# A change to a kernel

A Trainium2 kernel in raw Bass. Each change is traced through the code before it is run; then its result is given, and at the end why.

## The inputs

From the reference program:

~~~python
kernel_name = 'mk_pixart_resid_d1_seqx_r4_e6dc56'
~~~

The reference program's inputs, by name, type and shape:

~~~text
x: float32 [4, 512, 256]
cond_1024: float32 [4, 256]
ctx_1024: float32 [4, 512, 256]
mask_BxS_bf0: bool [4, 512]
mask_BxS2_bf0: bool [4, 512]
L0_xcond_n1_w: float32 [6, 512, 256]
L0_xcond_n1_b: float32 [6, 512]
L0_xcond_n2_w: float32 [6, 512, 256]
L0_xcond_n2_b: float32 [6, 512]
L0_xcond_n3_w: float32 [6, 512, 256]
L0_xcond_n3_b: float32 [6, 512]
L0_xcond_qkv_w: float32 [6, 768, 256]
L0_xcond_so_w: float32 [6, 256, 256]
L0_xcond_cq_w: float32 [6, 256, 256]
L0_xcond_ck_w: float32 [6, 256, 256]
L0_xcond_cv_w: float32 [6, 256, 256]
L0_xcond_co_w: float32 [6, 256, 256]
L0_xcond_f1_w: float32 [6, 1024, 256]
L0_xcond_f1_b: float32 [6, 1024]
L0_xcond_f2_w: float32 [6, 256, 1024]
L0_xcond_f2_b: float32 [6, 256]
L0_ffn_router_w: float32 [256, 8]
L0_ffn_router_b: float32 [8]
L0_ffn_w1: float32 [8, 256, 512]
L0_ffn_b1: float32 [8, 512]
L0_ffn_w2: float32 [8, 512, 256]
L0_ffn_b2: float32 [8, 256]
~~~

## The kernel

This version passes the check below. Parts that the changes do not touch are left out, as marked.

~~~python
from contextlib import ExitStack
import numpy as np
import concourse.bass as bass
from concourse import mybir
F32, BF16, U8, U32 = mybir.dt.float32, mybir.dt.bfloat16, mybir.dt.uint8, mybir.dt.uint32
ALU, ACT, AX = mybir.AluOpType, mybir.ActivationFunctionType, mybir.AxisListType.X
NL, D, H, DFF, HD = 6, 256, 16, 1024, 16
B, S = 4, 512
T = B * S
NE, FE, CAP = 8, 512, 640
P = 128
KD = D // P
TT = S // P
NT = T // P
CT = CAP // P
NJ = 2 * B
EPS = 1e-5
ROW = D + 4
PAD_DMAS = NE + 1
RING2 = 2
# ... lines 21 to 43 stand in the diff
K_PARTS = (0, 1, 0, 2, 1, 0)
NPROD = len(Q_PARTS)
HALF = 64
BLOCK = NPROD // 2 * HD
FIRST_ROWS = BLOCK + 1
# ... lines 49 to 56 stand in the diff
    def __init__(self):
        self.layer = 0
    def at(self, count, per_layer):
        return count + self.layer * per_layer
    def jobs(self, k, per_job):
        return self.at(k * per_job, NJ * per_job)
def is_cross(k):
    return k % NJ >= B
def head_of(g, i):
    return H // 2 * (i // 2) + 2 * g + i % 2
def first_rows(e):
    return HALF * e
def second_rows(e):
    return HALF * (1 - e)
def run_slots(eng, place, head0, slot):
    head0()
    slot(0, p2=False, p1=True, tail=False, head=True)
    slot(1, p2=True, p1=True, tail=False, head=True)
    with eng.Fori(0, NL - 1) as layer:
        place.layer = layer
        for k in range(2, 2 + NJ):
            slot(k, p2=True, p1=True, tail=True, head=True)
    place.layer = NL - 2
    for k in range(2 + NJ, 2 * NJ):
        slot(k, p2=True, p1=True, tail=True, head=k + 1 < 2 * NJ)
    slot(2 * NJ, p2=True, p1=False, tail=True, head=False)
    slot(2 * NJ + 1, p2=False, p1=False, tail=True, head=False)
def build(nc, a, out):
    with ExitStack() as top:
        sb = lambda name, shape, dt=F32: top.enter_context(nc.sbuf_tensor(name, shape, dt))
# ... lines 87 to 90 left out
        eps = sb("eps", [P, 1])
        maskrow = sb("maskrow", [2 * B, S], BF16)
# ... lines 93 to 95 left out
        with ExitStack() as attention:
            stack = lambda name: attention.enter_context(nc.sbuf_tensor(name, [P, H, S], BF16))
            qs = [stack(f"qstack{i}") for i in range(2)]
# ... lines 99 to 104 left out
def prepare(nc, a, x, mod, ident, identb, eps, maskrow, qs, ks, condT, nb):
    with ExitStack() as ctx:
        sb = lambda name, shape, dt=F32: ctx.enter_context(nc.sbuf_tensor(name, shape, dt))
        sem = lambda name: ctx.enter_context(nc.semaphore(name))
# ... lines 109 to 117 left out
        ps = ctx.enter_context(nc.psum_tensor("pps", [P, 2, 512], F32))
# ... lines 119 to 133 left out
        def _(sp):
            for i in range(NT // TT):
                tiles = slice(TT * i, TT * (i + 1))
                sp.dma_start(x[:, tiles, :], a["x"].rearrange("(t p) d -> p t d", p=P)[:, tiles, :]).then_inc(s_x[i], 16)
# ... lines 138 to 145 left out
        def _(pool):
# ... lines 147 to 149 left out
            pool.memset(eps[:, :], EPS).then_inc(s_const, 1)
# ... lines 151 to 156 left out
            for i in range(2):
                for e in range(2):
                    heads = slice(8 * e, 8 * e + 8)
                    first, second = first_rows(e) + 32, second_rows(e) + 32
                    pool.memset(pairs_of(qs[i][first:first + 32, heads, :]), TWO_ONES).then_inc(s_rows, 1)
                    pool.memset(pairs_of(qs[i][second:second + 32, heads, :]), 0.0).then_inc(s_rows, 1)
                    pool.memset(pairs_of(ks[i][first:first + 32, heads, :]), 0.0).then_inc(s_rows, 1)
                    pool.memset(pairs_of(ks[i][second:second + 32, heads, :]), TWO_ONES).then_inc(s_rows, 1)
# ... lines 165 to 180 left out
        def _(act):
# ... lines 182 to 184 left out
            nc.scalar.activation(lnv[:, :], mv[:, :, 1], ACT.Ln, bias=eps[:, 0:1]).then_inc(s_rs, 1)
# ... lines 186 to 188 left out
            nc.scalar.activation(gb[:, :], ps[:, 0, :], ACT.Copy).then_inc(s_gbc, 1)
        @blk.vector
        def _(dve):
# ... lines 192 to 207 left out
            nc.vector.tensor_scalar(ve[:, :], mv[:, :, 1], EPS, None, ALU.add).then_inc(s_rs, 1)
            dve.wait_ge(s_rs, 3)
            link(nc.vector.scalar_tensor_tensor(t1[:, :], y0[:, :], -0.5, y0[:, :], ALU.mult, ALU.mult))
            link(nc.vector.tensor_tensor(t1[:, :], t1[:, :], ve[:, :], ALU.mult))
            link(nc.vector.scalar_tensor_tensor(y0[:, :], t1[:, :], 1.5, y0[:, :], ALU.add, ALU.mult))
            for t in range(NT):
                ins = nc.vector.tensor_scalar(x[:, t, :], x[:, t, :], mv[:, t, 0:1], y0[:, t:t + 1],
                                              ALU.subtract, ALU.mult)
# ... lines 216 to 218 left out
            link(nc.vector.tensor_scalar(maskrow[:, :], mask8[:, :].bitcast(U8), MASKED, None, ALU.mult))
# ... lines 220 to 223 left out
def modulation(nc, mod, nb, bank, g, m):
    w = min(4, 3 * NL - 4 * g)
    src = bank[:, m * P:m * P + 32 * w].rearrange("p (j c) -> p j c", j=w)[:, :, 0:B]
    return nc.vector.scalar_tensor_tensor(mod[:, 4 * g:4 * g + w, m, :], src, 1.0 if m < 2 else 0.0,
                                          nb[:, 4 * g:4 * g + w, m:m + 1].to_broadcast([P, w, B]), ALU.add, ALU.add)
def layers(nc, a, x, mod, ident, identb, eps, maskrow, rows, acc, s_pad, qs, ks, condT, nb):
    with ExitStack() as ctx:
        sb = lambda name, shape, dt=F32: ctx.enter_context(nc.sbuf_tensor(name, shape, dt))
        sem = lambda name: ctx.enter_context(nc.semaphore(name))
# ... lines 233 to 238 left out
        parts = [sb(f"parts{w}", [P, 2, KD, S], BF16) for w in range(2)]
        low = sb("low", [P, KD, S], BF16)
        ropep = sb("ropep", [P, 4, S])
        rot = sb("rot", [P, KD, S])
        prob = sb("prob", [P, 8, S])
        v = [sb(f"v{b}", [P, TT, VROW]) for b in range(2)]
# ... lines 245 to 255 stand in the diff
        nw2 = [wide(wf1[:, :, :], 2), wide(wf2[:, :, :], 2)]
        nw4 = wcross[:, :, :, :].rearrange("p a k o -> p (a k o)").rearrange("p (i k o) -> p i k o", i=2, k=KD)
        norm_weights = {1: [nw1[:, i] for i in range(4)], 2: [nw2[i // 2][:, i % 2] for i in range(4)],
                        3: [nw2[i // 2][:, i % 2] for i in range(4)], 4: [nw4[:, i] for i in range(2)]}
        cos = sb("cos", [P, S])
        sin = sb("sin", [P, S])
        negmax = sb("negmax", [P, 2, TT, H // 2])
# ... lines 263 to 275 stand in the diff
        ps2 = psum("ps2", RING2)
        psv = psum("psv", 1)
        side = psum("side", 1)
# ... lines 279 to 286 left out
        s_mload = [sem(f"shift_loaded{i}") for i in range(2)]
        s_nw = [sem(f"norm_weights_loaded{g}") for g in range(5)]
        s_vones = sem("v_ones_set")
        s_p1full = sem("scores_ready")
        s_p1free = sem("scores_reduced")
        s_p2full = sem("shifted_ready")
# ... lines 293 to 298 stand in the diff
        s_var = sem("variance_ready")
        s_ln = sem("log_ready")
        s_guess = sem("rstd_guess_ready")
        s_xnat = sem("normed_ready")
        s_rot = sem("rope_done")
        s_hi = sem("high_part_ready")
        s_r1 = sem("high_residual_ready")
        s_mid = sem("mid_part_ready")
# ... lines 307 to 312 stand in the diff
        SECOND_DMAS = 16 * 4
        PART_DMAS = 16 * NPROD
# ... lines 315 to 330 stand in the diff
            tail, head = k >= 2, k + 1 < 2 * NJ
            places = places_of(k)
            plan = {i: [] for i in range(2 * SLOT_UNITS)}
            for g, (at, at_T) in NORM_WEIGHTS.get(k, {}).items():
                plan[at].append(("G", g))
                plan[at_T].append(("GT", g))
            if k == -1:
                plan[0] = [(w, c) for w in ("HT", "HQ", "HK") for c in range(2)]
                return plan
            def put(*names):
                for name in names:
# ... lines 342 to 348 stand in the diff
                put("HT", "HQ", "HK")
            if p2:
                plan[places["M"][1]].append(("M", 1))
            if p1:
                plan[places["M"][0]].append(("M", 0))
            if is_ffn(k):
                put("LT", "F1", "F2")
            return plan
        number, start = {}, {}
        for k in range(-1, 2 * NJ + 2):
# ... lines 359 to 362 left out
        assert start[2 + NJ] - start[2] == CHUNKS_PER_LAYER
        def wait_filled(eng, place, k, what, c):
            eng.wait_ge(s_full, place.at(number[(k, what, c)] + 1, CHUNKS_PER_LAYER))
        def wait_read(eng, place, k, what, c):
            eng.wait_ge(s_read, place.at(number[(k, what, c)] + 1, CHUNKS_PER_LAYER))
        def cross_before(j):
# ... lines 369 to 374 stand in the diff
            if what == "LT":
                j = k - 2
                return 3 * (j // NJ) + 2, j % B
            j = k + 1
            return 3 * (j // NJ) + (1 if is_cross(j) else 0), j % B
        @blk.sync
        def _(sp):
            place = Place()
            def at_layer(name, k):
                layer = place.layer + k // NJ
# ... lines 385 to 389 left out
            def load_cross_ffn(k):
                for i in range(4):
                    sp.dma_start(wcross[:, i, :, :], at_layer("wcross", k)[:, i].rearrange("l (k p) o -> p (l k) o", p=P)).then_inc(s_wcross, 16)
                sp.dma_start(wf1[:, :, :], at_layer("f1T", k).rearrange("l (k p) o -> p (l k) o", p=P)).then_inc(s_wffn, 16)
# ... lines 394 to 405 stand in the diff
                    for hf in range(2):
                        sp.wait_ge(s_first[hf], place.jobs(j, FIRST_DMAS))
                        sp.wait_ge(s_second[hf], place.jobs(j, SECOND_DMAS))
                sp.wait_ge((s_hi, s_mid, s_low)[part], place.jobs(j, 2) + w + 1)
# ... lines 410 to 413 left out
            def load_first(j, hf):
                if j >= 2:
                    sp.wait_ge(s_p2full, place.jobs(j - 2, 64) + 32 * (hf + 1))
                row = j % NJ
                for e in range(2):
                    at = first_rows(e)
                    heads = slice(8 * e + 4 * hf, 8 * e + 4 * hf + 4)
                    for w, stack in enumerate((qs, ks)):
                        sp.dma_start(stack[j % 2][at:at + BLOCK, heads, :],
                                     bounce[w][0:NPROD // 2].rearrange("r (c h) n -> (r c) h n", h=H)[:, heads, :]).then_inc(s_first[hf], 16)
                    sp.dma_start(ks[j % 2][at + BLOCK:at + BLOCK + 1, heads, :],
                                 maskrow[row:row + 1, None, :].to_broadcast([1, 4, S])).then_inc(s_first[hf], 16)
            def load_second(j, hf):
                for e in range(2):
                    at = second_rows(e)
                    heads = slice(8 * e + 4 * hf, 8 * e + 4 * hf + 4)
                    for w, stack in enumerate((qs, ks)):
                        sp.dma_start(stack[j % 2][at:at + BLOCK, heads, :],
                                     bounce[w][NPROD // 2:NPROD].rearrange("r (c h) n -> (r c) h n", h=H)[:, heads, :]).then_inc(s_second[hf], 16)
            def write_and_load(j):
# ... lines 434 to 438 left out
                for w in range(2):
                    sp.wait_ge(s_bounce[w], place.jobs(j + 1, PART_DMAS))
# ... lines 441 to 452 left out
            def slot(k, p2, p1, tail, head):
                side_done = place.at(start[k], CHUNKS_PER_LAYER)
                for g in NORM_WEIGHTS.get(k, {}):
# ... lines 456 to 461 stand in the diff
                if head and is_cross(k + 1):
                    wait_filled(sp, place, k, "HV", 1)
                    b = (k + 1) % B
                    sp.dma_start(ctxT[:, :, :], a["ctxT"].rearrange("(k p) n -> p k n", p=P)[:, :, b * S:(b + 1) * S]).then_inc(s_ctx, 16)
                if k % NJ == 6 and k < NJ:
# ... lines 467 to 477 stand in the diff
                e = k - NJ - 2
                if 0 <= e < NE:
                    sp.dma_start(rows[e * CAP:(e + 1) * CAP, :], a["empty"]).then_inc(s_pad, 16)
                if e == 0:
                    sp.dma_start(acc[T:T + CAP, :], a["empty"][:, 0:D]).then_inc(s_pad, 16)
            run_slots(sp, place, head0, slot)
# ... lines 484 to 489 stand in the diff
                if j or w:
                    pool.wait_ge(s_mid, done)
                    pool.wait_ge(s_low, done)
                nc.gpsimd.tensor_tensor(rot[:, 0, :], ropep[:, 0, :], ropep[:, 1, :], ALU.subtract).then_inc(s_rot, 1)
                nc.gpsimd.tensor_tensor(rot[:, 1, :], ropep[:, 2, :], ropep[:, 3, :], ALU.add).then_inc(s_rot, 1)
# ... lines 495 to 497 left out
                if w == 1:
                    pool.wait_ge(s_bounce[0], place.jobs(j + 1, PART_DMAS))
                elif j:
                    pool.wait_ge(s_bounce[1], place.jobs(j, PART_DMAS))
                nc.gpsimd.tensor_tensor(low[:, :, :], rot[:, :, :], parts[w][:, 1, :, :], ALU.subtract).then_inc(s_low, 1)
# ... lines 503 to 509 stand in the diff
                if tail and is_cross(k - 2):
                    j = k - 2
                    tiles = slice(TT * (j % B), TT * (j % B + 1))
                    pool.wait_ge(s_xnat, norms(place, k, "LT", 1))
# ... lines 514 to 519 stand in the diff
            place = Place()
            def begin(k, what, c):
                n = number[(k, what, c)]
                if n >= 1:
                    pe.wait_ge(s_read, place.at(n, CHUNKS_PER_LAYER))
                return side[:, 0, :]
            def transposes(bank, tiles):
                for i, tile in enumerate(tiles):
                    tr = nc.tensor.transpose(bank[:, i * P:(i + 1) * P], tile, ident[:, :])
                tr.then_inc(s_full, 1)
            def project_T(bank, w, act_T, m):
                for k in range(KD):
                    mm = nc.tensor.matmul(bank, w[:, k, m * P:(m + 1) * P], act_T[:, k, :], start=(k == 0), stop=(k == KD - 1))
                mm.then_inc(s_full, 1)
            def project(bank, w, act_T, t0, nk):
                for i in range(2):
                    t = t0 + i
                    for k in range(nk):
                        mm = nc.tensor.matmul(bank[:, i * D:(i + 1) * D], act_T[:, k, t * P:(t + 1) * P], w[:, k, :],
# ... lines 539 to 557 stand in the diff
                    if c == 0:
                        pe.wait_ge(s_xnat, norms(place, k, what, 1))
                    transposes(begin(k, what, c), [xnat[:, t, c * P:(c + 1) * P] for t in range(TT)])
                elif what in ("HQ", "HK", "HV"):
                    j = k if what == "HV" else k + 1
                    i = ("HQ", "HK", "HV").index(what)
                    if i == 0 and c == 0:
                        wait_read(pe, place, k, "HT", 0)
                        wait_read(pe, place, k, "HT", 1)
                        pe.wait_ge(s_wcross if is_cross(j) else s_wself, place.at(64 * (j // NJ + 1), 64))
# ... lines 568 to 571 left out
                    if i < 2:
                        project_T(begin(k, what, c), w, src, c)
                    else:
                        project(begin(k, what, c), w, src, 2 * c, KD)
                elif what == "G":
                    pe.wait_ge(s_nw[c], 16 * len(norm_weights[c]))
                    bank = begin(k, what, c)
                    for kk in range(KD):
                        for i in range(4):
                            weights = norm_weights[c][min(i, len(norm_weights[c]) - 1)]
                            mm = nc.tensor.matmul(bank[32 * i:32 * i + 32, :], condT[:, kk, :], weights[:, kk, :],
                                                  start=(kk == 0), stop=(kk == KD - 1))
                    mm.then_inc(s_full, 1)
                elif what == "GT":
                    wait_read(pe, place, k, "G", c)
                    transposes(begin(k, what, c), [gb[:, m * P:(m + 1) * P] for m in range(4)])
                elif what == "M":
                    j = k - 1 if c == 1 else k
                    pe.wait_ge(s_mpart, place.jobs(j, 2) + c + 1)
                    bank = begin(k, what, c)
                    for t in range(TT):
                        mm = nc.tensor.matmul(bank[0:16, t * P:(t + 1) * P], mpart[:, c, t, :, :, :].rearrange("p e a b -> p (e a b)"),
                                              identb[:, :], start=True, stop=True)
                    mm.then_inc(s_full, 1)
                elif what == "F1":
                    th, cc = divmod(c, 4)
                    if c == 0:
                        wait_read(pe, place, k, "LT", 0)
                        wait_read(pe, place, k, "LT", 1)
                        pe.wait_ge(s_wffn, place.at(64 * ((k - 2) // NJ + 1), 64))
                    bank = begin(k, what, c)
# ... lines 603 to 608 left out
                    mm.then_inc(s_full, 1)
                elif what == "F2":
# ... lines 611 to 613 left out
                    bank = begin(k, what, c)
                    for f in range(FT):
                        mm = nc.tensor.matmul(bank[:, 0:D], hT[th][:, f, t * P:(t + 1) * P], wf2[:, f, :], start=(f == 0), stop=(f == FT - 1))
                    mm.then_inc(s_full, 1)
            def pass2(j, u, i):
                g, kt = divmod(u, TT)
                q, kk = qs[j % 2], ks[j % 2]
                if u % 8 == 0 and i == 0:
                    pe.wait_ge(s_second[u // 8], place.jobs(j + 1, SECOND_DMAS))
                    pe.wait_ge(s_mload[u // 8], place.jobs(j + 1, 32))
                h, n = head_of(g, i), 4 * u + i
                if j > 0 or n >= RING2:
                    pe.wait_ge(s_prob, place.jobs(j, 64) + n - 1)
                nc.tensor.matmul(ps2[:, n % RING2, :], kk[0:ROWS, h, kt * P:(kt + 1) * P], q[0:ROWS, h, :],
                                 start=True, stop=True).then_inc(s_p2full, 1)
            def pv(j, u):
                g, kt = divmod(u, TT)
                if kt == 0 and (j > 0 or u > 0):
                    pe.wait_ge(s_os, place.jobs(j, 4) + g)
                pe.wait_ge(s_prob, place.jobs(j, 64) + 4 * u + 4)
# ... lines 634 to 638 left out
            def pass1(j, n):
                m, t = divmod(n, TT)
                if n % 16 == 0:
                    pe.wait_ge(s_first[n // 16], place.jobs(j + 1, FIRST_DMAS))
                if j > 0 or n >= 2:
                    pe.wait_ge(s_p1free, place.jobs(j, PAIRS) + n - 1)
# ... lines 645 to 653 left out
            def slot(k, p2, p1, tail, head):
                plan = slot_chunks(k)
                for u in range(SLOT_UNITS):
                    if p2:
                        pass2(k - 1, u, 0)
                    if p1:
                        pass1(k, 2 * u)
                        pass1(k, 2 * u + 1)
                    if p2:
# ... lines 663 to 665 left out
                    if p2:
                        pass2(k - 1, u, 2)
                    if u and p2:
                        pv(k - 1, u - 1)
                    elif u == 0 and tail:
                        pv(k - 2, SLOT_UNITS - 1)
                    if p2:
# ... lines 673 to 677 left out
        def _(act):
            place = Place()
            act.preload_act_table_set(EXP_SET)
            def exp(j, u, i):
                n = 4 * u + i
                act.wait_ge(s_p2full, place.jobs(j, 64) + n + 1)
                if i == 0 and (j > 0 or u >= 2):
                    act.wait_ge(s_pv, place.jobs(j, 16) + u - 1)
# ... lines 686 to 693 stand in the diff
                act.wait_ge(s_var, norms(place, k, what, 1))
                nc.scalar.activation(lnv[:, :], mv[:, :, 1], ACT.Ln, bias=eps[:, 0:1]).then_inc(s_ln, 1)
                act.wait_ge(s_ln, norms(place, k, what, 1))
                nc.scalar.activation(y0[:, :], lnv[:, :], ACT.Exp, scale=-0.5).then_inc(s_guess, 1)
            def modulate(k, what, c):
# ... lines 699 to 708 left out
                nc.scalar.activation((nT if what == "LT" else xnT)[:, c, :], side[:, 0, :], ACT.Identity, scale=g, bias=be).then_inc(s_read, 1)
            def hi(j, w):
                act.wait_ge(s_rot, place.jobs(j, 4) + 2 * w + 2)
                if j > 0:
                    act.wait_ge(s_bounce[w], place.jobs(j, PART_DMAS))
                nc.scalar.activation(parts[w][:, 0, :, :], rot[:, :, :], ACT.Copy).then_inc(s_hi, 1)
            def mid(j, w):
                act.wait_ge(s_r1, place.jobs(j, 2) + w + 1)
                nc.scalar.activation(parts[w][:, 1, :, :], rot[:, :, :], ACT.Copy).then_inc(s_mid, 1)
            def gelu(k, th):
                wait_read(act, place, k, "F1", 4 * th + 3)
                nc.scalar.activation(hT[th][:, :, :], hT[th][:, :, :], ACT.Gelu).then_inc(s_gelu, 1)
                act.preload_act_table_set(EXP_SET)
            def side_work(k, what, c):
# ... lines 723 to 731 stand in the diff
                elif what == "HV":
                    wait_filled(act, place, k, what, c)
                    if k >= 2:
                        act.wait_ge(s_pv, place.jobs(k - 1, 16))
                    dst = v[k % 2][:, 2 * c:2 * c + 2, 0:H * (HD + 1)].rearrange("p t (h e) -> p t h e", h=H)[:, :, :, 0:HD]
                    nc.scalar.activation(dst, bank.rearrange("p (t h d) -> p t h d", t=2, h=H), ACT.Copy).then_inc(s_read, 1)
                elif what == "M":
                    j = k - 1 if c == 1 else k
                    wait_filled(act, place, k, what, c)
                    if j > 0:
                        act.wait_ge(s_mload[c], place.jobs(j, 32))
                    nc.scalar.activation(mrow[:, c, :], bank[0:16, :], ACT.Copy).then_inc(s_read, 1)
            def head0():
                rstd_guess(-1, "HT")
                for c in range(2):
                    modulate(-1, "HT", c)
# ... lines 748 to 751 left out
            def slot(k, p2, p1, tail, head):
                plan = slot_chunks(k)
                ffn = is_ffn(k)
                places = places_of(k)
                splits = places["SPLIT"]
                for at in range(2 * SLOT_UNITS):
                    u, half = divmod(at, 2)
                    if p2:
                        exp(k - 1, u, 2 * half)
                        exp(k - 1, u, 2 * half + 1)
                    if half == 1:
                        if u == 0 and tail:
                            copy_group(k, k - 2, TT - 1)
                        elif u and p2 and u % TT == 0:
# ... lines 766 to 768 left out
                    for of, what, steps in norm_steps(k):
                        if at == steps["guess"]:
                            rstd_guess(of, what)
                    if head and at in splits:
                        step, n = divmod(splits.index(at), 2)[::-1]
                        (hi, mid)[step](k + 1, n)
                    if ffn and at in places["GELU"]:
                        gelu(k, places["GELU"].index(at))
            run_slots(act, place, head0, slot)
        @blk.vector
        def _(dve):
            place = Place()
            steps = [0]
            def step(ins):
                steps[0] += 1
                ins.then_inc(s_dve, 1)
                return steps[0]
            def wait_step(n):
                dve.wait_ge(s_dve, place.at(n, DVE_PER_LAYER))
            def stats(k, what, t):
                j = k - 2 if what == "LT" else k + 1
# ... lines 790 to 797 stand in the diff
            def aggregate(what):
                wait_step(steps[0])
                nc.vector.memset(fence_at[:, :], 0.0)
                for t in range(TT):
                    n = step(nc.vector.bn_aggr(mv[:, t, :], st[:, t, :]))
                wait_step(n)
                nc.vector.tensor_scalar(ve[:, :], mv[:, :, 1], EPS, None, ALU.add).then_inc(s_var, 1)
            def normalise(k, what):
                j = k - 2 if what == "LT" else k + 1
                dve.wait_ge(s_guess, norms(place, k, what, 1))
                wait_step(step(nc.vector.scalar_tensor_tensor(lnv[:, :], y0[:, :], -0.5, y0[:, :], ALU.mult, ALU.mult)))
                wait_step(step(nc.vector.tensor_tensor(lnv[:, :], lnv[:, :], ve[:, :], ALU.mult)))
                wait_step(step(nc.vector.scalar_tensor_tensor(y0[:, :], lnv[:, :], 1.5, y0[:, :], ALU.add, ALU.mult)))
            def normed(k, what, t):
                j = k - 2 if what == "LT" else k + 1
                ins = nc.vector.tensor_scalar(xnat[:, t, :], x[:, TT * (j % B) + t, :], mv[:, t, 0:1], y0[:, t:t + 1],
                                              ALU.subtract, ALU.mult)
                if t == TT - 1:
                    ins.then_inc(s_xnat, 1)
            def maximum(j, n):
                m, t = divmod(n, TT)
                dve.wait_ge(s_p1full, place.jobs(j, PAIRS) + n + 1)
# ... lines 820 to 822 left out
            def shift_parts(j, hf):
                dve.wait_ge(s_p1free, place.jobs(j, PAIRS) + 16 * (hf + 1))
                by_side = lambda ap: ap[:, hf, :, :].rearrange("p t (e j) -> p t e j", e=2)
                wait_step(step(nc.vector.tensor_copy(mpart[:, hf, :, :, 0, :], by_side(negmax))))
# ... lines 827 to 842 stand in the diff
                            dve.wait_ge(s_table, 32)
                        else:
                            dve.wait_ge(s_rot, place.jobs(j, 4) + 2 * w)
                    first, second = (cos, sin) if c == 0 else (sin, cos)
                    nc.vector.tensor_tensor(ropep[:, c, :], bank, first[:, :], ALU.mult)
                    nc.vector.tensor_tensor(ropep[:, 2 + c, :], bank, second[:, :], ALU.mult).then_inc(s_read, 1)
                elif what == "GT":
                    for m in range(4):
                        ins = modulation(nc, mod, nb, bank, c, m)
                    ins.then_inc(s_read, 1)
                elif what == "F1":
                    th, cc = divmod(c, 4)
                    for i in range(2):
                        f = 2 * cc + i
                        ins = nc.vector.tensor_scalar(hT[th][:, f, :], bank[:, i * D:(i + 1) * D], f1b[:, f:f + 1], None, ALU.add)
                    ins.then_inc(s_read, 1)
                elif what == "F2":
# ... lines 860 to 863 left out
                    nc.vector.tensor_tensor(x[:, t, :], x[:, t, :], bank[:, 0:D], ALU.add).then_inc(s_read, 1)
                else:
                    j = k - 2
                    t0 = TT * (j % B) + 2 * c
                    nc.vector.tensor_tensor(x[:, t0:t0 + 2, :], x[:, t0:t0 + 2, :], bank.rearrange("p (t d) -> p t d", t=2),
                                            ALU.add).then_inc(s_read, 1)
            def head0():
                for t in range(TT):
                    stats(-1, "HT", t)
                aggregate("HT")
                normalise(-1, "HT")
                for t in range(TT):
                    normed(-1, "HT", t)
                for w, name in enumerate(("HQ", "HK")):
# ... lines 878 to 883 left out
                    nc.vector.tensor_tensor(rot[:, 1, :], ropep[:, 2, :], ropep[:, 3, :], ALU.add).then_inc(s_rot, 1)
# ... lines 885 to 890 left out
            def slot(k, p2, p1, tail, head):
                if k == 2:
                    steps_at_loop[0] = steps[0]
# ... lines 894 to 899 stand in the diff
                    if p1 and half == 0:
                        maximum(k, at)
                        if both:
# ... lines 903 to 912 stand in the diff
                                stats(of, what, t)
                        if at == norm["aggregate"]:
                            aggregate(what)
                        if at == norm["newton"]:
                            normalise(of, what)
                        for t in range(TT):
                            if at == norm["tiles"][t]:
                                normed(of, what, t)
                if p1:
                    shift_parts(k, 1)
            steps_at_loop = [0]
            run_slots(dve, place, head0, slot)
def experts(nc, a, x, ident, eps, out, rows, acc, s_pad):
    with ExitStack() as ctx:
        sb = lambda name, shape, dt=F32: ctx.enter_context(nc.sbuf_tensor(name, shape, dt))
        sem = lambda name: ctx.enter_context(nc.semaphore(name))
# ... lines 929 to 964 left out
        at = sb("at", [P, 2, NT])
# ... lines 966 to 968 left out
        ps = ctx.enter_context(nc.psum_tensor("eps8", [P, 8, 512], F32))
# ... lines 970 to 1002 left out
        PARTS = [(e, h) for e in range(NE) for h in range(2)]
        tiles_of = lambda h: range(3) if h == 0 else range(3, CT)
        @blk.sync
        def _(sp):
            x_tiles = a["x"].rearrange("(t p) d -> p t d", p=P)
            for i in range(NT // TT):
                tiles = slice(TT * i, TT * (i + 1))
                sp.dma_start(xin[:, tiles, :], x_tiles[:, tiles, :]).then_inc(s_xin[i], 16)
            sp.dma_start(rw[:, :, :], a["rw"].rearrange("(k p) e -> p k e", p=P)).then_inc(s_small, 16)
            sp.dma_start(rb[:, :], a["rb"].to_broadcast([P, NE])).then_inc(s_small, 16)
            sp.dma_start(token[:, :], a["token"]).then_inc(s_small, 16)
            sp.dma_start(b1[:, :, :], a["b1"]).then_inc(s_small, 16)
            sp.dma_start(b2[:, :, :].rearrange("p e d -> p (e d)"), a["b2"].to_broadcast([P, NE * D])).then_inc(s_small, 16)
# ... lines 1016 to 1020 left out
            for i in range(NT // TT):
                tiles = slice(TT * i, TT * (i + 1))
                sp.wait_ge(s_sum, i + 1)
                sp.dma_start(acc[0:T, :].rearrange("(t p) d -> p t d", p=P)[:, tiles, :], x[:, tiles, :]).then_inc(s_acc, 16)
# ... lines 1025 to 1041 left out
        def _(pool):
# ... lines 1043 to 1056 left out
            for e in range(NE):
                pool.wait_ge(s_xg[e % 3], 16 * (e // 3 + 1))
                for j in range(CT):
# ... lines 1060 to 1062 left out
                    pool.indirect_dma_start(acc, bass.IndirectOffsetOnAxis(xg[:, e % 3, j, D:D + 1].bitcast(U32), 0), yb[:, e % 2, j, :], None,
                                            compute_op=ALU.add).then_inc(s_add, 16)
        @blk.tensor
        def _(pe):
# ... lines 1067 to 1110 left out
            def outputs(n):
                e, h = PARTS[n]
                tiles = list(tiles_of(h))
                for i, j in enumerate(tiles):
                    m = 3 * e + j // 2 if h == 0 else 3 * e + 2
                    bank = ps[:, 6 + m % 2, :]
# ... lines 1117 to 1136 left out
        def _(act):
            act.preload_act_table_set(EXP_SET)
            act.wait_ge(s_var, 1)
            nc.scalar.activation(lnv[:, :], mv[:, :, 1], ACT.Ln, bias=eps[:, 0:1]).then_inc(s_ln, 1)
            act.wait_ge(s_ln, 1)
            nc.scalar.activation(y0[:, :], lnv[:, :], ACT.Exp, scale=-0.5).then_inc(s_guess, 1)
            for n in range(NT // TT * KD):
                tt, k = divmod(n, KD)
                act.wait_ge(s_zTf, n + 1)
                nc.scalar.activation(zT[:, k, tt * S:(tt + 1) * S], ps[:, n % 2, :], ACT.Copy).then_inc(s_zTr, 1)
# ... lines 1147 to 1156 left out
            def gated(n):
                e, h = PARTS[n]
                act.wait_ge(s_gate, e + 1)
                for j in tiles_of(h):
                    act.wait_ge(s_yr, 3 * e + j // 2 + 1 if h == 0 else 3 * e + 3)
                    nc.scalar.activation(yb[:, e % 2, j, :], yb[:, e % 2, j, :], ACT.Copy, scale=gate[:, e, j:j + 1]).then_inc(s_yg, 1)
# ... lines 1163 to 1168 left out
        def _(dve):
            steps = [0]
            def link(ins):
                steps[0] += 1
                ins.then_inc(s_d, 1)
                dve.wait_ge(s_d, steps[0])
# ... lines 1175 to 1181 left out
            for i in range(NT // TT):
                tiles = slice(TT * i, TT * (i + 1))
                dve.wait_ge(s_xin[i], 16)
                nc.vector.tensor_tensor(x[:, tiles, :], x[:, tiles, :], xin[:, tiles, :], ALU.add).then_inc(s_sum, 1)
# ... lines 1186 to 1188 left out
            nc.vector.tensor_scalar(ve[:, :], mv[:, :, 1], EPS, None, ALU.add).then_inc(s_var, 1)
# ... lines 1190 to 1194 left out
            for t in range(NT):
                nc.vector.tensor_scalar(zrow[:, t, 0:D], x[:, t, :], mv[:, t, 0:1], y0[:, t:t + 1],
                                        ALU.subtract, ALU.mult).then_inc(s_z, 1)
# ... lines 1198 to 1218 left out
            nc.vector.tensor_tensor(pickb[:, :, :], pick[:, 0, :, :], pick[:, 1, :, :], ALU.add).then_inc(s_pick, 1)
# ... lines 1220 to 1238 left out
            def gates(e):
# ... lines 1240 to 1245 left out
                nc.vector.tensor_tensor(gate[:, e, :], gate[:, e, :], first[:, e, :], ALU.add).then_inc(s_gate, 1)
# ... lines 1247 to 1254 left out
            def biased(n):
# ... lines 1256 to 1258 left out
                for first_tile, count in (((0, 2), (2, 1)) if h == 0 else ((3, 2),)):
                    m = 3 * e + (first_tile // 2 if h == 0 else 2)
                    dve.wait_ge(s_yf, m + 1)
                    nc.vector.tensor_tensor(yb[:, e % 2, first_tile:first_tile + count, :],
                                            ps[:, 6 + m % 2, 0:count * D].rearrange("p (t d) -> p t d", t=count),
                                            b2[:, e:e + 1, :].to_broadcast([P, count, D]), ALU.add).then_inc(s_yr, 1)
# ... lines 1265 to 1326 left out
~~~

## The check

Each version is built for the chip and then run in the instruction-level simulator with its race detector on. The run must end, and the outputs must be finite and agree with the reference within bounds. A version can fail by a data race, a semaphore race, a deadlock, NaN or inf, wrong values, a read of memory that it has not written, or a refusal by the build. The simulator fills memory that was never written with NaN and refuses most reads of bytes that still belong to an earlier tile. The race detector takes semaphore waits and drains, with what follows from them, as order. Queue order serves between TensorE's matmuls and transposes, except in the row-tile case below; on another engine it does not order a compute instruction's write after an earlier compute instruction's read, whatever the distance. It also counts as data races, when nothing orders them, two engines on one PSUM bank and 32-partition quadrant, reads included; two matmuls from different row tiles of one tiling mode into one bank and quadrant; and two Pool instructions in which different Q7 cores both read or both write the same 16 partitions, the cores being counted from each operand's start partition. A wait on an engine's compute instruction covers its earlier compute instructions. Most reads of SBUF or PSUM bytes last written under another tensor's name are refused, padding included.

## Change 1, to the kernel above

~~~diff
--- before.py
+++ after.py
@@ -21,23 +21,17 @@
 PAIRS = 32
 NORM_WEIGHTS = {0: {1: (18, 20), 2: (22, 24), 4: (26, 28)}, 1: {3: (25, 27)}}
 SHORT = {
-    "M": [23, 0], "HV": [1, 3], "T1": [2, 4, 6, 8], "HT": [5, 7], "HQ": [9, 11], "HK": [13, 15],
-    "T2": [16, 18], "O": [19, 21], "SPLIT": (13, 15, 19, 21),
-    "LN_NEXT": dict(stats=[22, 22, 23, 23], aggregate=24, guess=25, newton=26, tiles=[27, 27, 28, 28]),
-}
-SHORT_AFTER_LONG = {
-    "M": [24, 0], "HV": [1, 3], "T1": [2, 4, 6, 8], "HT": [7, 9], "HQ": [10, 12], "HK": [14, 16],
-    "T2": [17, 18], "O": [20, 21], "SPLIT": (14, 16, 20, 22),
-    "LN_HT": dict(stats=[0, 0, 0, 0], aggregate=1, guess=2, newton=3, tiles=[3, 4, 4, 5]),
-    "LN_NEXT": dict(stats=[22, 22, 23, 23], aggregate=24, guess=25, newton=26, tiles=[27, 27, 28, 28]),
+    "M": [25, 0], "HV": [1, 3], "HT": [6, 8], "HQ": [9, 11], "HK": [12, 14], "O": [18, 20],
+    "SPLIT": (14, 16, 19, 21), "PARTS": 23, "RECIP": 8, "NORM": (14, 15),
+    "LN_HT": dict(stats=[0, 0, 1, 1], aggregate=1, guess=2, newton=3, tiles=[3, 3, 4, 4]),
 }
 LONG = {
-    "M": [29, 0], "HV": [1, 3], "T1": [2, 4, 5, 6], "T2": [7, 8], "O": [9, 10], "HT": [11, 12], "HQ": [13, 14],
-    "HK": [15, 17], "LT": [16, 18], "F1": [19, 20, 21, 22, 23, 24, 25, 26], "F2": [27, 28, 30, 31],
-    "SPLIT": (16, 18, 20, 22), "GELU": (23, 27),
-    "LN_LT": dict(stats=[10, 10, 10, 10], aggregate=11, guess=12, newton=13, tiles=[13, 14, 14, 15]),
+    "M": [27, 0], "HV": [1, 3], "HT": [6, 8], "O": [11, 12], "HQ": [14, 15], "HK": [16, 18], "LT": [17, 19],
+    "F1": [20, 21, 22, 23, 24, 25, 26, 27], "F2": [28, 29, 30, 31],
+    "SPLIT": (17, 19, 21, 23), "GELU": (24, 28), "PARTS": 25, "RECIP": 5, "NORM": (9, 10),
+    "LN_HT": dict(stats=[0, 0, 1, 1], aggregate=1, guess=2, newton=3, tiles=[3, 3, 4, 4]),
+    "LN_LT": dict(stats=[12, 12, 12, 12], aggregate=13, guess=13, newton=14, tiles=[14, 14, 15, 15]),
 }
-LONG_AFTER_LONG = {**LONG, "LN_HT": dict(stats=[0, 0, 0, 0], aggregate=1, guess=2, newton=3, tiles=[3, 4, 4, 5])}
 SLOT_UNITS = 16
 MASKED = -3.0e38
 Q_PARTS = (0, 0, 1, 0, 1, 2)
@@ -49,8 +43,8 @@
 ROWS = HALF + BLOCK + 2
 VROW = H * (HD + 1) + HD
 FT = DFF // P
-CHUNKS_PER_LAYER = 200
-DVE_PER_LAYER = 196
+CHUNKS_PER_LAYER = 152
+DVE_PER_LAYER = 164
 TWO_ONES = 1.0 + 0x3F80 / 2 ** 23
 EXP_SET = "natural_log_exp_and_others"
 class Place:
@@ -245,11 +239,11 @@
         xnT = sb("xnT", [P, KD, S])
         ctxT = sb("ctxT", [P, KD, S])
         osum = sb("osum", [P, 4, S])
-        anat = sb("anat", [P, TT, D])
+        nT = sb("nT", [P, KD, S])
         hT = [sb(f"hT{th}", [P, FT, S // 2]) for th in range(2)]
         xnat = hT[1][:, 4:8, :]
         aT = hT[0][:, 0:4, :].rearrange("p (k a) n -> p k (a n)", k=KD)
-        nT = anat[:, :, :].rearrange("p (k a) n -> p k (a n)", k=KD)
+        recips = nT
         gb = hT[0][:, 4:6, :].rearrange("p a n -> p (a n)")
         wide = lambda ap, n: ap.rearrange("p a b -> p (a b)").rearrange("p (i k o) -> p i k o", i=n, k=KD)
         nw1 = wide(prob[:, :, :], 4)
@@ -263,13 +257,17 @@
         mres = sb("mres", [P, 2, TT, H // 2])
         mpart = sb("mpart", [P, 2, TT, 2, 2, H // 4], BF16)
         mrow = sb("mrow", [16, 2, S], BF16)
-        recip = sb("recip", [P, TT, H])
+        den = sb("den", [P, H * S // P])
+        recip = sb("recip", [P, H * S // P])
         st = sb("st", [P, TT, 6])
         mv = sb("mv", [P, TT, 2])
         lnv = sb("lnv", [P, TT])
         y0 = sb("y0", [P, TT])
         ve = sb("ve", [P, TT])
         fence_at = sb("fence_at", [P, 1])
+        pool_fence = sb("pool_fence", [P, 1])
+        sums = [nc.dram_tensor(f"value_sums{i}", (H, 32, S), F32, kind="Internal").ap() for i in range(2)]
+        inverse = [nc.dram_tensor(f"inverse{i}", (H, S), F32, kind="Internal").ap() for i in range(2)]
         bounce = [nc.dram_tensor(f"bounce{i}", (NPROD, D, S), BF16, kind="Internal").ap() for i in range(2)]
         psum = lambda name, n: ctx.enter_context(nc.psum_tensor(name, [P, n, 512], F32))
         ps1 = psum("ps1", 4)
@@ -293,6 +291,12 @@
         s_prob = sem("probs_ready")
         s_pv = sem("pv_unit_done")
         s_os = sem("pv_group_copied")
+        s_sums = [sem(f"value_sums_written{i}") for i in range(2)]
+        s_den = sem("probability_sums_loaded")
+        s_recip = sem("reciprocals_ready")
+        s_inv = sem("reciprocals_written")
+        s_aload = sem("attention_loaded")
+        s_anorm = sem("attention_normed")
         s_full = sem("chunk_filled")
         s_read = sem("chunk_read")
         s_gelu = sem("gelu_done")
@@ -307,6 +311,7 @@
         s_low = sem("low_part_ready")
         s_mpart = sem("shift_parts_ready")
         s_bias = sem("ffn_bias_added")
+        s_fence = sem("pool_waited")
         s_dve = sem("dve_step")
         blk = ctx.enter_context(nc.Block())
         FIRST_DMAS = 16 * 6
@@ -315,16 +320,13 @@
         def is_ffn(k):
             return k >= 2 and is_cross(k - 2)
         def places_of(k):
-            after_long = k < 2 or is_ffn(k - 1) or k == 2
-            return ((SHORT, SHORT_AFTER_LONG), (LONG, LONG_AFTER_LONG))[is_ffn(k)][after_long]
+            return LONG if is_ffn(k) else SHORT
         def norm_steps(k):
             steps, places = [], places_of(k)
-            if "LN_HT" in places and k + 1 < 2 * NJ:
+            if k + 1 < 2 * NJ:
                 steps.append((k, "HT", places["LN_HT"]))
             if "LN_LT" in places:
                 steps.append((k, "LT", places["LN_LT"]))
-            if "LN_NEXT" in places and "LN_HT" not in places_of(k + 1) and k + 2 < 2 * NJ:
-                steps.append((k + 1, "HT", places["LN_NEXT"]))
             return steps
         def slot_chunks(k):
             p2, p1 = 1 <= k <= 2 * NJ, k < 2 * NJ
@@ -342,7 +344,7 @@
                     for c, at in enumerate(places[name]):
                         plan[at].append((name, c))
             if tail:
-                put("T1", "T2", "O")
+                put("O")
             if p1:
                 put("HV")
             if head:
@@ -369,6 +371,8 @@
             return (j // NJ) * B + max(0, j % NJ - B) if j > 0 else 0
         def norm_index(k, what):
             return min(k + 1, 2 * NJ) + (what == "LT" and k + 1 < 2 * NJ) + cross_before(k - 2)
+        def wait_sums(eng, place, j):
+            eng.wait_ge(s_sums[j % 2], place.at(64 * (j // 2 + 1), 32 * NJ))
         def norms(place, k, what, add=0):
             return place.at(norm_index(k, what) + add, NJ + B)
         def norm_row(k, what):
@@ -394,12 +398,9 @@
                 sp.dma_start(wf2[:, :, :], at_layer("f2T", k).rearrange("l (k p) o -> p (l k) o", p=P)).then_inc(s_wffn, 16)
                 sp.dma_start(f1b[:, :], at_layer("f1b", k).rearrange("l p f -> p (l f)")).then_inc(s_wffn, 16)
                 sp.dma_start(f2b[:, :], at_layer("f2b", k).to_broadcast([P, D])).then_inc(s_wffn, 16)
-            def shift_rows(k, j, hf):
-                wait_read(sp, place, k, "M", hf)
-                for e in range(2):
-                    at = second_rows(e) + BLOCK
-                    heads = slice(8 * e + 4 * hf, 8 * e + 4 * hf + 4)
-                    sp.dma_start(qs[j % 2][at:at + 2, heads, :], mrow[8 * e:8 * e + 8, hf, :]).then_inc(s_mload[hf], 16)
+            def write_sums(j, g):
+                sp.wait_ge(s_os, place.jobs(j, 4) + g + 1)
+                sp.dma_start(sums[j % 2][4 * g:4 * g + 4].rearrange("h r n -> (h r) n"), osum[:, g, :]).then_inc(s_sums[j % 2], 16)
             def write_part(j, w, part):
                 order = (Q_PARTS, K_PARTS)[w]
                 if part == 0 and w == 0 and j > 0:
@@ -456,6 +457,8 @@
                     if k:
                         sp.wait_ge(s_full, start[k])
                     load_norm_weights(g)
+                if tail:
+                    write_sums(k - 2, 3)
                 if k % NJ == 2 and p1:
                     sp.wait_ge(s_full, side_done)
                     load_cross_ffn(k)
@@ -467,11 +470,12 @@
                     sp.wait_ge(s_full, side_done)
                     load_self(k + NJ)
                 if p2:
-                    shift_rows(k, k - 1, 1)
+                    write_sums(k - 1, 0)
                 if head:
                     write_and_load(k + 1)
-                if p1:
-                    shift_rows(k, k, 0)
+                if p2:
+                    write_sums(k - 1, 1)
+                    write_sums(k - 1, 2)
                 if head:
                     load_first(k + 1, 1)
                     load_second(k + 1, 1)
@@ -484,6 +488,7 @@
         @blk.gpsimd
         def _(pool):
             place = Place()
+            fences = [0]
             def split(k, j, w):
                 done = place.jobs(j, 2) + w
                 wait_read(pool, place, k, ("HQ", "HK")[w], 1)
@@ -503,7 +508,38 @@
             def head0():
                 for b in range(2):
                     pool.memset(v[b][:, :, :], 1.0).then_inc(s_vones, 1)
+            def shift_rows(k, j, hf):
+                wait_read(pool, place, k, "M", hf)
+                waited()
+                for e in range(2):
+                    at = second_rows(e) + BLOCK
+                    heads = slice(8 * e + 4 * hf, 8 * e + 4 * hf + 4)
+                    pool.dma_start(qs[j % 2][at:at + 2, heads, :], mrow[8 * e:8 * e + 8, hf, :]).then_inc(s_mload[hf], 16)
+            def waited():
+                if fences[0]:
+                    pool.wait_ge(s_fence, place.at(fences[0], 48))
+                fences[0] += 1
+                nc.gpsimd.tensor_tensor(pool_fence[:, :], eps[:, :], eps[:, :], ALU.add).then_inc(s_fence, 1)
+            def load_attention(k, j):
+                wait_sums(pool, place, j)
+                waited()
+                pool.dma_start(den[:, :], sums[j % 2][:, HD].rearrange("h (c n) -> h c n", c=P // H)).then_inc(s_den, 16)
+                pool.wait_ge(s_full, place.at(start[k], CHUNKS_PER_LAYER))
+                waited()
+                for kk in range(KD):
+                    pool.dma_start(aT[:, kk, :], sums[j % 2][8 * kk:8 * kk + 8, 0:HD]).then_inc(s_aload, 16)
+                pool.wait_ge(s_recip, place.jobs(j + 1, 1))
+                waited()
+                pool.dma_start(inverse[j % 2].rearrange("h (c n) -> (h c) n", c=P // H), recip[:, :]).then_inc(s_inv, 16)
+                pool.wait_ge(s_inv, place.jobs(j + 1, 16))
+                waited()
+                for kk in range(KD):
+                    pool.dma_start(recips[:, kk, :], inverse[j % 2][8 * kk:8 * kk + 8, None, :].to_broadcast([8, HD, S])).then_inc(s_aload, 16)
             def slot(k, p2, p1, tail, head):
+                if p2:
+                    shift_rows(k, k - 1, 1)
+                if tail:
+                    load_attention(k, k - 2)
                 if head:
                     split(k, k + 1, 0)
                     split(k, k + 1, 1)
@@ -514,6 +550,8 @@
                     pool.wait_ge(s_wffn, place.at(64 * (j // NJ + 1), 64))
                     nc.gpsimd.tensor_tensor(x[:, tiles, :], x[:, tiles, :], f2b[:, None, :].to_broadcast([P, TT, D]),
                                             ALU.add).then_inc(s_bias, 1)
+                if p1:
+                    shift_rows(k, k, 0)
             run_slots(pool, place, head0, slot)
         @blk.tensor
         def _(pe):
@@ -539,19 +577,9 @@
                                               start=(k == 0), stop=(k == nk - 1))
                 mm.then_inc(s_full, 1)
             def side_work(k, what, c):
-                if what == "T1":
+                if what == "O":
                     if c == 0:
-                        pe.wait_ge(s_os, place.jobs(k - 1, 4))
-                    transposes(begin(k, what, c), [osum[:, g, c * P:(c + 1) * P] for g in range(4)])
-                elif what == "T2":
-                    if c == 0:
-                        wait_read(pe, place, k, "T1", 2)
-                        wait_read(pe, place, k, "T1", 3)
-                    transposes(begin(k, what, c), [anat[:, t, c * P:(c + 1) * P] for t in range(TT)])
-                elif what == "O":
-                    if c == 0:
-                        wait_read(pe, place, k, "T2", 0)
-                        wait_read(pe, place, k, "T2", 1)
+                        pe.wait_ge(s_anorm, place.jobs(k - 1, 2))
                     w = wcross if is_cross(k - 2) else wself
                     project(begin(k, what, c), w[:, 3], aT, 2 * c, KD)
                 elif what in ("HT", "LT"):
@@ -686,8 +714,8 @@
                 nc.scalar.activation(prob[:, 4 * (u % 2) + i, :], ps2[:, n % RING2, :], ACT.Exp,
                                      scale=HD ** -0.5).then_inc(s_prob, 1)
             def copy_group(k, j, g):
-                if g == 0 and k >= 2:
-                    wait_filled(act, place, k, "T1", 3)
+                if j > 0 and g == 0:
+                    wait_sums(act, place, j - 1)
                 act.wait_ge(s_pv, place.jobs(j, 16) + 4 * g + 4)
                 nc.scalar.activation(osum[:, g, :], psv[:, 0, :], ACT.Copy).then_inc(s_os, 1)
             def rstd_guess(k, what):
@@ -723,9 +751,6 @@
                 bank = side[:, 0, :]
                 if what in ("HT", "LT"):
                     modulate(k, what, c)
-                elif what == "T2":
-                    wait_filled(act, place, k, what, c)
-                    nc.scalar.activation(aT[:, c, :], bank, ACT.Copy).then_inc(s_read, 1)
                 elif what == "G":
                     wait_filled(act, place, k, what, c)
                     nc.scalar.activation(gb[:, :], bank, ACT.Copy).then_inc(s_read, 1)
@@ -790,8 +815,6 @@
                 if t == 0:
                     if what == "LT":
                         wait_read(dve, place, k, "O", 1)
-                    elif "LN_HT" not in places_of(k):
-                        wait_read(dve, place, k - 1, "O", 1)
                     elif steps[0]:
                         wait_step(steps[0])
                 step(nc.vector.bn_stats(st[:, t, :], x[:, TT * (j % B) + t, :]))
@@ -827,16 +850,11 @@
                 wait_step(step(nc.vector.tensor_tensor(by_side(mres), by_side(negmax), mpart[:, hf, :, :, 0, :], ALU.subtract)))
                 nc.vector.tensor_copy(mpart[:, hf, :, :, 1, :], by_side(mres)).then_inc(s_mpart, 1)
             def side_work(k, what, c):
-                if what not in ("T1", "HQ", "HK", "O", "F1", "F2", "GT"):
+                if what not in ("HQ", "HK", "O", "F1", "F2", "GT"):
                     return
                 wait_filled(dve, place, k, what, c)
                 bank = side[:, 0, :]
-                if what == "T1":
-                    heads = bank.rearrange("p (h e) -> p h e", h=H)
-                    wait_step(step(nc.vector.reciprocal(recip[:, c, :], heads[:, :, HD])))
-                    nc.vector.tensor_tensor(anat[:, c, :].rearrange("p (h d) -> p h d", h=H), heads[:, :, 0:HD],
-                                            recip[:, c, :, None].to_broadcast([P, H, HD]), ALU.mult).then_inc(s_read, 1)
-                elif what in ("HQ", "HK"):
+                if what in ("HQ", "HK"):
                     j, w = k + 1, int(what == "HK")
                     if c == 0:
                         if j == 0 and w == 0:
@@ -894,6 +912,7 @@
                 if k == 2 + NJ:
                     assert steps[0] - steps_at_loop[0] == DVE_PER_LAYER, steps[0] - steps_at_loop[0]
                 plan = slot_chunks(k)
+                places = places_of(k)
                 for at in range(2 * SLOT_UNITS):
                     u, half = divmod(at, 2)
                     both = any(what in ("HQ", "HK", "O", "F1", "F2") for what, c in plan[2 * u])
@@ -903,10 +922,17 @@
                             maximum(k, at + 1)
                     if p1 and half == 1 and not both:
                         maximum(k, at)
-                    if p1 and at == 16:
-                        shift_parts(k, 0)
                     for what, c in plan[at]:
                         side_work(k, what, c)
+                    if p1 and at == places["PARTS"]:
+                        shift_parts(k, 0)
+                    if tail and at == places["RECIP"]:
+                        dve.wait_ge(s_den, place.jobs(k - 1, 16))
+                        nc.vector.reciprocal(recip[:, :], den[:, :]).then_inc(s_recip, 1)
+                    if tail and at in places["NORM"]:
+                        kk = places["NORM"].index(at)
+                        dve.wait_ge(s_aload, place.jobs(k - 1, 64))
+                        nc.vector.tensor_tensor(aT[:, kk, :], aT[:, kk, :], recips[:, kk, :], ALU.mult).then_inc(s_anorm, 1)
                     for of, what, norm in norm_steps(k):
                         for t in range(TT):
                             if at == norm["stats"][t]:
~~~

### Trace

1. The diff in order.
 - Schedules: SHORT and LONG lose T1 and T2, SHORT also loses LN_NEXT, and both gain PARTS, RECIP, NORM and a shared LN_HT.
 - Constants: CHUNKS_PER_LAYER 152, DVE_PER_LAYER 164.
 - SBUF: `anat` becomes `nT`; `recips = nT`; new `den`, `recip` [128, 64] and `pool_fence`.
 - DRAM: new `sums[2]` (16, 32, 512) and `inverse[2]` (16, 512).
 - Semaphores: s_sums x2, s_den, s_recip, s_inv, s_aload, s_anorm, s_fence.
 - SP: `write_sums` replaces `shift_rows`. Pool: `shift_rows`, `waited`, `load_attention`.
 - PE: T1 and T2 are gone, and O waits on s_anorm. ACT: `copy_group` waits on s_sums. DVE: reciprocal and the two multiplies.

2. CHUNKS_PER_LAYER. Per short slot: M 2, HV 2, HT 2, HQ 2, HK 2, O 2 = 12. A long slot adds LT 2, F1 8, F2 4, giving 26. A layer has 4 long and 4 short slots: 104 + 48 = 152. This agrees, and the assert covers it. The G and GT chunks lie in slots 0 and 1.

3. DVE_PER_LAYER, counting `step` calls. `shift_parts` shows one on tensor_copy, one on mres and possibly more, per half. Norms take 4 stats + 4 aggr + 3 Newton = 11. Norms per layer are 8 HT + 4 LT = 12, giving 132. The remaining 32 is 8 slots x 2 halves x 2. 132 + 32 = 164, which agrees. The old count was 132 + 32 + 32 (T1 reciprocals) = 196, also consistent.

4. Pool fence count: 48 per layer, 6 per slot. `shift_rows` calls `waited` twice per slot, and `load_attention` calls it four times: 6 x 8 = 48. `fences[0]` is a Python counter, and inside Fori `place.at` adds layer x 48. After the loop body the count continues from one layer's worth while place.layer = NL - 2 = 4. The loop runs layers 0 to 4, if `Fori(0, NL - 1)` excludes its end, and the epilogue at layer 4 with counts past one layer is consistent with the other counters. Slot 0 has one fence (p1), slot 1 two; the loop then starts at 3. The first trip waits for 3 and ends at 51; the next starts with 3 + 48. Consistent.

5. What does `waited` order? The wait precedes a Pool tensor_tensor which reads `eps` and writes `pool_fence`. Consecutive `pool_fence` writes are ordered by the s_fence wait. `eps` is written in prepare under the same name. The Pool DMA that follows is issued after the waits on the Pool queue, which suffices for order. The first `waited` in slot 0 has no previous fence, so it has nothing to wait for.

6. s_sums: is the count right? `wait_sums` for job j wants 64 x (j//2 + 1) plus layer x 32 x NJ = 256 on s_sums[j % 2]. Each job has 4 writes x 16 = 64, and a layer has four jobs per parity: 256. This agrees. Could increments of job j + 2 meet a wait for job j? The writes of j + 2 need s_os from its copies, far later. In `copy_group`, `wait_sums(act, j - 1)` runs at g == 0, before osum[:, 0] is overwritten. All four writes of job j - 1 are then done, so overwriting `osum` is safe.

7. Overwriting sums[j % 2] by job j + 2. `write_sums(j + 2, 0)` runs on SP in slot j + 3. The reads of sums for j are Pool's `den` load and the `aT` loads in slot j + 2. SP waits on s_os for job j + 2, whose copies follow exp and pv in slot j + 3. Is the aT load in its past? O of slot j + 2 waits s_anorm, DVE waits s_aload, all 64 of it; PE in slot j + 3 follows O in queue, pv follows, ACT waits s_pv, and s_os reaches SP. The `den` read completed before the reciprocal through s_den and s_recip, which Pool awaited before s_inv and s_aload. Ordered.

8. Overwriting `aT` (hT[0][0:4]) by Pool. Earlier users: O of the previous slot read by PE, and hT[0] in F1, Gelu and F2, and `gb`. Pool waits `s_full >= start[k]`, so all chunks of earlier slots are filled. F2 and O matmuls are done, which implies GELU done. For `gb`, GT fills in slots 0 and 1; the first load_attention is k = 2, and start[2] covers them. `xnat` is hT[1][4:8], disjoint. The F1 writes on DVE in slot k are later than O. DVE's F1 waits s_full past O. Ordered.

9. `recips = nT`. Earlier users: LT modulation written by ACT, read by F1 matmuls of slot k - 1; s_full >= start[k] covers them. DVE's multiply read of recips in job j - 1 precedes s_anorm, then O, then s_full. LT modulate in slot k writes nT after LT fills at 17: LT needs LN_LT after O's x update, so the recips reads are over. Pool's wait on s_full precedes the recips DMAs. Closed.

10. s_aload counting. Four DMAs per job: 64. The DVE wait is jobs(k - 1, 16 x 4) = (k - 2 + 1) x 64 for j = k - 2. The wait takes the full total, so both aT and recips are loaded. s_den 16 and s_inv 16 match one DMA each. s_anorm: O waits jobs(k - 1, 2), two per job. Good.

11. Shapes. sums view: (h r) n = 4 x 32 = 128 partitions for osum[:, g, :]. Does osum row 32i + e hold head 4g + i? `pv` uses head_of(g, i) over ps rows, left out. head_of(g, i) = 8(i//2) + 2g + i % 2: group 0 holds heads 0, 1, 8, 9, not 0..3. The old T1 read `osum[:, g, c*P:...]` transposed, placing column block g, row block i, into bank column g x 128 + 32i + e, then `bank.rearrange("p (h e) -> p h e", h=H)` with h = 16 and e = 32, so h = 4g + i. The old order therefore was h = 4g + i at aT row h x 16 + d, and O used the same wself[:, 3]. The new sums index is also 4g + i, and aT row h x 16 + d: identical. Closed.

12. Denominator: row HD = 16 of each 32 in the old code, `heads[:, :, HD]`, and now `sums[:, HD]`. den (h c) = 16 x 8 partitions, n = 64: H x S // P = 64. Rows 17..31 of osum come from psv, whose weights include VROW padding set to 1.0; their values are finite and written. The aT DMA goes from [8, 16, 512] to [128, 512]: the destination is 2-D, the source 3-D. Element orders match; the passing shift load likewise matches [2, 4, S] with [8, S], so such mixed dims are accepted by that code. `inverse[...][8kk:8kk+8, None, :].to_broadcast([8, HD, S])` is a stride-0 source, and the Trainium skill permits a repeating source. The order (h, d, n) matches.

13. Deadlock: does Pool's new order block? Slot k Pool: shift_rows(k - 1, 1) needs M c=1 at step 0. load_attention needs write_sums(k - 2, 3) by SP, issued early in slot k after the tail copy at ACT u = 0. Before it on SP in slot k - 1 are load_first and load_second of job k: those depend on split k, finished in that slot. RECIP at step 8 on DVE blocks HQ (9) until den arrives. Pool waits s_full >= start[k], satisfied when PE starts slot k. s_recip then comes from DVE step 8; NORM at 14 waits s_aload; DVE in between does HQ at 9 and HK at 12, which need s_rot for the previous w. With HK c=0 at 12, DVE waits s_rot jobs(j, 4) + 2, that is split(w=0) on Pool, which comes after load_attention. load_attention needs only s_recip from step 8, before it. No cycle in SHORT. In LONG, RECIP 5, NORM 9 and 10, O 11, HQ 14: no cycle. ACT in SHORT: hi at 14 needs s_rot from Pool, after load_attention; ACT owes load_attention nothing later.

14. SP in slot k, `write_sums(k - 1, 0)` before `write_and_load(k + 1)`: s_os group 0 of job k - 1 comes at u = 4 of slot k, step 9. ACT's copy at g = 0 waits sums of k - 2, written earlier on SP. The write then lets write_and_load go. `write_sums(k - 1, 1)` sits behind write_and_load, whose parts need split steps up to 21 (23 in LONG) and bounce; copies to osum[1], [2] have no dependence on SP. load_first(hf=0) for job k + 1 waits s_p2full jobs(k - 1) + 32, reached in slot k at the end of u = 7. Fine. Copy g = 0 of the next job waits s_sums: group 3 is written at the head of the next slot, after load_first(k + 1, 1), which waits the 64th p2. Fine.

15. shift_rows on Pool: qs rows written for job k, half 0, at the end of slot k, after splits of k + 1. M at 25 requires PARTS at 23: negmax of half 0 done by n = 15. pass2(k, 0) in slot k + 1 waits s_mload; Pool's splits are finished by step 21. ACT's M c=1 sits at 0. DMA hazard: rows qs[k % 2] last read by pass2 of job k - 2, whose end preceded load_first's wait. Pool has wait_read M of slot k only; M's chunk on PE follows pass2(k - 2) in slot k - 1 by queue, and s_full then s_read carry it. Waits on PE M cover earlier matmuls. Race with load_second? It writes BLOCK rows only; the memset's rows are old, and ordered in prepare's block end.

16. The s_mload total: per job per hf 2 x 16 = 32, unchanged. mrow reuse: ACT waits s_mload jobs(j, 32), unchanged. DMA from Pool is SWDGE; all 16 increments come per DMA. Descriptor counts are small.

17. LN_HT for every slot: stats at 0 read x for j = k + 1. For k + 1 = job of batch b, which O update or FFN wrote it? Job k + 1 of the next attention on batch b has its predecessor at job k - 3, whose O is in slot k - 1: done on DVE at 20 and F2 at 31 for long slots. stats waits only wait_step(steps[0]), and the x-adds of O and F2 increment s_read, not s_dve. In the long case the F2 c=3 add at step 31 precedes stats at 0 of the next slot; after it comes shift_parts(k, 1), whose wait_step calls wait on later DVE compute instructions, and a wait on an engine's compute instruction covers its earlier compute instructions. At steps[0] the wait covers those shift_parts steps. Where p1 is false (slot 2NJ) no next HT exists. x written by Pool's s_bias comes before F2, at lines left out that presumably wait; the change leaves them alone. Closed.

18. HT chunks at 6: xnat tiles at 3 and 4 write hT[1][4:8] at the start of slot k. After LONG, F2 of slot k - 1 reads hT[1] in PE; the DVE F2 adds waited s_full through c=3, so the reads are over. Before, LN_HT did the same after long. After SHORT, xnat's last reader was HT at 8 of the previous slot; DVE's HQ waited past it. In the long slot LT normed at 14, 15 overwrites xnat, after HT read at 8 and O's s_full at 12. Good. mv, y0 reuse: LN_LT aggregate at 13, guess on ACT at 13 writes y0, ordered through s_var after normed tiles at 4; the step chain covers the earlier reads.

19. NORM reads aT and recips, and in-place multiply is element-aligned. Both SBUF inputs start at partition 0. DVE reciprocal on fp32 SBUF is legal. `den` reuse: the next den DMA follows s_recip by Pool's own earlier wait. `recip` overwritten by DVE at the next job: the s_inv write finished, through s_aload awaited by DVE at NORM. Space: 64 fp32 twice less 64 fp32 old, about 260 bytes; nT equals anat's 4 KiB. Semaphores: eight more; no total can be formed.

20. Forecast: no fault followed. The riskiest new access is the Pool load into `aT` and `recips`, which alias hT[0] and nT; `pool.wait_ge(s_full, place.at(start[k], CHUNKS_PER_LAYER))` closes it. What remains is the unseen total of semaphores and rules on the DMA views.

Verdict before the run: it passes the check (chance of passing: 77 in 100).

### Result

The version passed the check. It also gave the right result on a Trainium2 chip.

## Why change 1 passed

A near version failed with a semaphore race:

~~~text
SemaphoreRace: SP (I-444) increments semaphore 142:value_sums_written from 64 to 80 and is not ordered after Pool (I-1890)'s wait for it >= 64, which can be met by SP (I-363) (incremented it to 32), SP (I-365) (incremented it to 48), SP (I-387) (incremented it to 64) and also by SP (I-365) (incremented it to 48), SP (I-387) (incremented it to 64) and this update: on hardware the wait may pass after either.
~~~

From that version to this one (the hunks that bear on the fault; 3 others are left out):

~~~diff
--- before.py
+++ after.py
@@ -291,5 +292,5 @@
         s_pv = sem("pv_unit_done")
         s_os = sem("pv_group_copied")
-        s_sums = sem("value_sums_written")
+        s_sums = [sem(f"value_sums_written{i}") for i in range(2)]
         s_den = sem("probability_sums_loaded")
         s_recip = sem("reciprocals_ready")
@@ -370,4 +372,6 @@
         def norm_index(k, what):
             return min(k + 1, 2 * NJ) + (what == "LT" and k + 1 < 2 * NJ) + cross_before(k - 2)
+        def wait_sums(eng, place, j):
+            eng.wait_ge(s_sums[j % 2], place.at(64 * (j // 2 + 1), 32 * NJ))
         def norms(place, k, what, add=0):
             return place.at(norm_index(k, what) + add, NJ + B)
@@ -397,5 +401,5 @@
             def write_sums(j, g):
                 sp.wait_ge(s_os, place.jobs(j, 4) + g + 1)
-                sp.dma_start(sums[j % 2][4 * g:4 * g + 4].rearrange("h r n -> (h r) n"), osum[:, g, :]).then_inc(s_sums, 16)
+                sp.dma_start(sums[j % 2][4 * g:4 * g + 4].rearrange("h r n -> (h r) n"), osum[:, g, :]).then_inc(s_sums[j % 2], 16)
             def write_part(j, w, part):
                 order = (Q_PARTS, K_PARTS)[w]
@@ -506,17 +511,27 @@
             def shift_rows(k, j, hf):
                 wait_read(pool, place, k, "M", hf)
+                waited()
                 for e in range(2):
                     at = second_rows(e) + BLOCK
                     heads = slice(8 * e + 4 * hf, 8 * e + 4 * hf + 4)
                     pool.dma_start(qs[j % 2][at:at + 2, heads, :], mrow[8 * e:8 * e + 8, hf, :]).then_inc(s_mload[hf], 16)
+            def waited():
+                if fences[0]:
+                    pool.wait_ge(s_fence, place.at(fences[0], 48))
+                fences[0] += 1
+                nc.gpsimd.tensor_tensor(pool_fence[:, :], eps[:, :], eps[:, :], ALU.add).then_inc(s_fence, 1)
             def load_attention(k, j):
-                pool.wait_ge(s_sums, place.jobs(j + 1, 64))
+                wait_sums(pool, place, j)
+                waited()
                 pool.dma_start(den[:, :], sums[j % 2][:, HD].rearrange("h (c n) -> h c n", c=P // H)).then_inc(s_den, 16)
                 pool.wait_ge(s_full, place.at(start[k], CHUNKS_PER_LAYER))
+                waited()
                 for kk in range(KD):
                     pool.dma_start(aT[:, kk, :], sums[j % 2][8 * kk:8 * kk + 8, 0:HD]).then_inc(s_aload, 16)
                 pool.wait_ge(s_recip, place.jobs(j + 1, 1))
+                waited()
                 pool.dma_start(inverse[j % 2].rearrange("h (c n) -> (h c) n", c=P // H), recip[:, :]).then_inc(s_inv, 16)
                 pool.wait_ge(s_inv, place.jobs(j + 1, 16))
+                waited()
                 for kk in range(KD):
                     pool.dma_start(recips[:, kk, :], inverse[j % 2][8 * kk:8 * kk + 8, None, :].to_broadcast([8, HD, S])).then_inc(s_aload, 16)
@@ -700,6 +715,6 @@
                                      scale=HD ** -0.5).then_inc(s_prob, 1)
             def copy_group(k, j, g):
-                if j > 0:
-                    act.wait_ge(s_sums, place.jobs(j - 1, 64) + 16 * (g + 1))
+                if j > 0 and g == 0:
+                    wait_sums(act, place, j - 1)
                 act.wait_ge(s_pv, place.jobs(j, 16) + 4 * g + 4)
                 nc.scalar.activation(osum[:, g, :], psv[:, 0, :], ACT.Copy).then_inc(s_os, 1)
~~~

The weakest place is the count on `s_sums`. Pool's `load_attention(k, k - 2)` runs in slot k, while SP in the same slot issues `write_sums(k - 1, 0)`. The near version put both jobs on one semaphore, so Pool's wait for 64 could be met by job 0's four writes, or by three of them and job 1's first. The message shows this: SP (I-444) takes the count from 64 to 80, unordered with Pool (I-1890)'s wait. The DMA page states the same rule: DMAs finish independently, so in-flight DMAs sharing a semaphore can satisfy a wait early, and each in-flight slot needs its own.

Now `s_sums[j % 2]` separates neighbouring jobs. `wait_sums` asks for all 64 increments of the parity, and 32 * NJ = 256 per layer is four jobs of 64. The next job on that parity, j + 2, writes in slot j + 3. Its `write_sums` waits on `s_os`, whose copy follows pv and, before it on TensorE, O of slot j + 2; O waited on `s_anorm`, reached only through Pool's loads and `s_aload`. Its increments are therefore ordered after Pool's wait. `copy_group` also waits for the full total once, at g == 0, where the near version waited for partial counts on the shared stream. Whether the fences of `waited` are needed is not run.

The trace in hindsight. The forecast was right. Step 6 decided it, naming the question of job j + 2's increments; step 7 supplied the chain through `s_anorm`, O and `s_os` that answers it. Step 8 is wrong in one point: it lists among the earlier users of the `aT` memory "and `gb`", but `gb` is `hT[0][:, 4:6, :]` and `aT` is `hT[0][:, 0:4, :]`, so they are disjoint; the closure is unharmed. The recounts of 152, 164, 48, 256 and 260 bytes hold. Step 12's finite padding rows and step 17's Pool-add order rested on left-out lines, and step 8's GELU order on an unseen wait. The result settles step 20's doubts about the semaphore total and the DMA views.

To carry over. When DMA writes of successive jobs feed one consumer wait, check whether the next job's increments are ordered after that wait or after the increments that it counts; alternate semaphores help only if the next reuse of each is ordered after one of the two.
